# A change to a kernel

A Trainium2 kernel in Tile for eight cores. Each change is traced through the code before it is run; then its result is given, and at the end why.

## The reference

~~~python
import numpy as np
import jax
import jax.numpy as jnp
def _softmax(x, axis=-1):
    return jax.nn.softmax(x, axis=axis)
def _gelu(x):
    return jax.nn.gelu(x, approximate=True)
def _silu(x):
    return jax.nn.silu(x)
def _sigmoid(x):
    return jax.nn.sigmoid(x)
def _layernorm(x, axis=-1, eps=1e-05):
    m = jnp.mean(x, axis=axis, keepdims=True)
    v = jnp.var(x, axis=axis, keepdims=True)
    return (x - m) / jnp.sqrt(v + eps)
def _scatter_add(tgt, idx, src, axis=0):
    return tgt.at[idx].add(src)
def _segment_sum(src, seg, n):
    return jax.ops.segment_sum(src, seg, n)
kernel_name = 'mk_macaron_d1_jaxref_r4_72aa84'
def setup_float32(seed: int=0):
    np.random.seed(seed)
    _w = jnp.asarray
    def _L0_attn_setup():
        import jax, jax.numpy as jnp
        import numpy as np
        B, S, D = (2, 512, 512)
        N_HEADS, N_KV_HEADS = (16, 4)
        HEAD_DIM = D // N_HEADS
        def _apply_rope(xh, positions):
            Dh = xh.shape[-1]
            half = Dh // 2
            freqs = 1.0 / 10000.0 ** (jnp.arange(half, dtype=jnp.float32) / half)
            angles = positions[:, None].astype(jnp.float32) * freqs[None, :]
            cos, sin = (jnp.cos(angles), jnp.sin(angles))
            xp = xh.reshape(*xh.shape[:-1], half, 2)
            x0, x1 = (xp[..., 0], xp[..., 1])
            r0 = x0 * cos - x1 * sin
            r1 = x0 * sin + x1 * cos
            return jnp.stack([r0, r1], axis=-1).reshape(xh.shape)
        key = jax.random.key(0)
        ks = jax.random.split(key, 5)
        x = jax.random.normal(ks[0], (B, S, D), dtype=jnp.float32)
        W_q = jax.random.normal(ks[1], (D, D), dtype=jnp.float32) * 0.02
        W_k = jax.random.normal(ks[2], (D, N_KV_HEADS * HEAD_DIM), dtype=jnp.float32) * 0.02
        W_v = jax.random.normal(ks[3], (D, N_KV_HEADS * HEAD_DIM), dtype=jnp.float32) * 0.02
        W_o = jax.random.normal(ks[4], (D, D), dtype=jnp.float32) * 0.02
        return {'x': x, 'W_q': W_q, 'W_k': W_k, 'W_v': W_v, 'W_o': W_o}
    _L0_attn_in = _L0_attn_setup()
    def _L0_ffn_setup():
        import jax, jax.numpy as jnp
        import numpy as np
        def _sparsify_2to4(h):
            B, S, I = h.shape
            g = h.reshape(B, S, I // 4, 4)
            a = jnp.abs(g)
            _, idx = jax.lax.top_k(a, 2)
            pos = jnp.arange(4)
            mask = (pos == idx[..., 0:1]) | (pos == idx[..., 1:2])
            return (g * mask.astype(g.dtype)).reshape(B, S, I)
        key = jax.random.key(0)
        k1, k2, k3, k4 = jax.random.split(key, 4)
        B, S, H, I = (4, 512, 512, 2048)
        x = jax.random.normal(k1, (B, S, H), dtype=jnp.float32)
        w_gate = jax.random.normal(k2, (H, I), dtype=jnp.float32) / np.sqrt(H)
        w_up = jax.random.normal(k3, (H, I), dtype=jnp.float32) / np.sqrt(H)
        w_down = jax.random.normal(k4, (I, H), dtype=jnp.float32) / np.sqrt(I)
        return {'x': x, 'w_gate': w_gate, 'w_up': w_up, 'w_down': w_down}
    _L0_ffn_in = _L0_ffn_setup()
    _d = {'L0_attn_x': _L0_attn_in['x'], 'L0_attn_W_q': _L0_attn_in['W_q'], 'L0_attn_W_k': _L0_attn_in['W_k'], 'L0_attn_W_v': _L0_attn_in['W_v'], 'L0_attn_W_o': _L0_attn_in['W_o'], 'L0_ffn_w_gate': _L0_ffn_in['w_gate'], 'L0_ffn_w_up': _L0_ffn_in['w_up'], 'L0_ffn_w_down': _L0_ffn_in['w_down']}
    _x0 = _d['L0_attn_x']
    _d['L0_attn_x'] = jax.random.normal(jax.random.fold_in(jax.random.key(0), 1), (8, 512, 512), dtype=_x0.dtype)
    del _x0
    return _d
def reference_float32(L0_attn_x, L0_attn_W_q, L0_attn_W_k, L0_attn_W_v, L0_attn_W_o, L0_ffn_w_gate, L0_ffn_w_up, L0_ffn_w_down):
    def _L0_attn_ref(x, W_q, W_k, W_v, W_o):
        import jax, jax.numpy as jnp
        import numpy as np
        B, S, D = (2, 512, 512)
        N_HEADS, N_KV_HEADS = (16, 4)
        HEAD_DIM = D // N_HEADS
        def _apply_rope(xh, positions):
            Dh = xh.shape[-1]
            half = Dh // 2
            freqs = 1.0 / 10000.0 ** (jnp.arange(half, dtype=jnp.float32) / half)
            angles = positions[:, None].astype(jnp.float32) * freqs[None, :]
            cos, sin = (jnp.cos(angles), jnp.sin(angles))
            xp = xh.reshape(*xh.shape[:-1], half, 2)
            x0, x1 = (xp[..., 0], xp[..., 1])
            r0 = x0 * cos - x1 * sin
            r1 = x0 * sin + x1 * cos
            return jnp.stack([r0, r1], axis=-1).reshape(xh.shape)
        b, s, d = x.shape
        positions = jnp.arange(s)
        rep = N_HEADS // N_KV_HEADS
        Q = (x @ W_q).reshape(b, s, N_HEADS, HEAD_DIM).transpose(0, 2, 1, 3)
        K = (x @ W_k).reshape(b, s, N_KV_HEADS, HEAD_DIM).transpose(0, 2, 1, 3)
        V = (x @ W_v).reshape(b, s, N_KV_HEADS, HEAD_DIM).transpose(0, 2, 1, 3)
        Qr = _apply_rope(Q, positions)
        K_rep = jnp.tile(K, (1, rep, 1, 1))
        V_rep = jnp.tile(V, (1, rep, 1, 1))
        Kr = _apply_rope(K_rep, positions)
        scores = jnp.einsum('bhqd,bhkd->bhqk', Qr, Kr) / HEAD_DIM ** 0.5
        weights = jax.nn.softmax(scores, axis=-1)
        out = jnp.einsum('bhqk,bhkd->bhqd', weights, V_rep)
        out = out.transpose(0, 2, 1, 3).reshape(b, s, d)
        return out @ W_o
    def _L0_ffn_ref(x, w_gate, w_up, w_down):
        import jax, jax.numpy as jnp
        import numpy as np
        def _sparsify_2to4(h):
            B, S, I = h.shape
            g = h.reshape(B, S, I // 4, 4)
            a = jnp.abs(g)
            _, idx = jax.lax.top_k(a, 2)
            pos = jnp.arange(4)
            mask = (pos == idx[..., 0:1]) | (pos == idx[..., 1:2])
            return (g * mask.astype(g.dtype)).reshape(B, S, I)
        h = jax.nn.silu(jnp.einsum('bsh,hi->bsi', x, w_gate)) * jnp.einsum('bsh,hi->bsi', x, w_up)
        h_sparse = _sparsify_2to4(h)
        return jnp.einsum('bsi,ih->bsh', h_sparse, w_down)
    x = L0_attn_x
    x = x + 0.5 * _L0_ffn_ref(_layernorm(x, axis=-1), L0_ffn_w_gate, L0_ffn_w_up, L0_ffn_w_down)
    x = x + _L0_attn_ref(_layernorm(x, axis=-1), L0_attn_W_q, L0_attn_W_k, L0_attn_W_v, L0_attn_W_o)
    x = x + 0.5 * _L0_ffn_ref(_layernorm(x, axis=-1), L0_ffn_w_gate, L0_ffn_w_up, L0_ffn_w_down)
    return x
_drawn_inputs = setup_float32
def setup_float32(seed=0):
    import zlib
    import numpy as np
    out = dict(_drawn_inputs(seed))
    spreads = {}
    factors = {'L0_attn_W_q': 8.0, 'L0_attn_W_k': 8.0, 'L0_attn_W_v': 5.002, 'L0_attn_W_o': 5.093}
    for name, (base, spread) in spreads.items():
        noise = np.random.default_rng([zlib.crc32(name.encode()), seed]).standard_normal(out[name].shape)
        drawn = base * np.exp(spread * noise) if base else spread * noise
        out[name] = jnp.asarray(drawn.astype(out[name].dtype))
    for name, factor in factors.items():
        out[name] = (out[name] * factor).astype(out[name].dtype)
    return out
def setup_inputs():
    return {k: jnp.asarray(v).astype(jnp.bfloat16) for k, v in setup_float32(0).items()}
def reference(**inputs):
    out = reference_float32(**{k: v.astype(jnp.float32) for k, v in inputs.items()})
    return jax.tree.map(lambda v: v.astype(jnp.bfloat16), out)
~~~

## The kernel

This version passes the check below.

~~~python
import numpy as np
import concourse.bass as bass
from concourse import mybir
BF = mybir.dt.bfloat16
F16 = mybir.dt.float16
F32 = mybir.dt.float32
I16 = mybir.dt.int16
U16 = mybir.dt.uint16
Alu = mybir.AluOpType
Act = mybir.ActivationFunctionType
AX = mybir.AxisListType.X
D, S, I = 512, 512, 2048
EPS = 1e-5
def input_shard_spec():
    return {"L0_attn_x": (("core_a", "core_b", "hbm"), None, None)}
def _tables():
    half = 16
    freqs = 1.0 / 10000.0 ** (np.arange(half, dtype=np.float32) / half)
    ang = np.arange(S, dtype=np.float32)[:, None] * freqs[None, :]
    cos, sin = np.cos(ang).astype(np.float32), np.sin(ang).astype(np.float32)
    c = np.zeros((32, S), np.float32)
    s = np.zeros((32, S), np.float32)
    c[0::2], c[1::2] = cos.T, cos.T
    s[0::2], s[1::2] = -sin.T, sin.T
    swap = np.zeros((128, 128), np.float32)
    for i in range(128):
        swap[i, i ^ 1] = 1.0
    r = np.float32(32.0 ** -0.25)
    return np.tile(c, (4, 1)) * r, np.tile(s, (4, 1)) * r, swap, np.eye(128, dtype=np.float32)
def kernel(tc, ins, outs):
    nc = tc.nc
    x_in = ins["L0_attn_x"]
    out = outs[0]
    V, A, G, PE = nc.vector, nc.scalar, nc.gpsimd, nc.tensor
    const = tc.sbuf_pool(name="const", bufs=1)
    work = tc.sbuf_pool(name="work", bufs=2)
    psum = tc.psum_pool(name="psum", bufs=1)
    with const as cp, work as wp, psum as pp:
        head = tc.manual_schedule()
        head.__enter__()
        xb = [cp.tile([128, D], BF, name=f"xb{t}") for t in range(4)]
        xr = x_in[0].rearrange("(t p) d -> t p d", p=128)
        ctab, stab, swapm, eye = _tables()
        ident = cp.tile([128, 128], F16, name="ident")
        swp = cp.tile([128, 128], F16, name="swp")
        cos_t = cp.tile([128, S], F16, name="cos_t")
        sin_t = cp.tile([128, S], F16, name="sin_t")
        wg = [cp.tile([128, 4, 512], BF, name=f"wg{b}") for b in range(4)]
        wu = [cp.tile([128, 4, 512], BF, name=f"wu{b}") for b in range(4)]
        wd = [cp.tile([128, 4, 512], BF, name=f"wd{b}") for b in range(4)]
        wq = cp.tile([128, 4, 512], BF, name="wq")
        wk = cp.tile([128, 4, 128], BF, name="wk")
        wv = cp.tile([128, 4, 128], BF, name="wv")
        wo = cp.tile([128, 4, 512], BF, name="wo")
        gr = ins["L0_ffn_w_gate"].rearrange("(k p) i -> p k i", p=128)
        ur = ins["L0_ffn_w_up"].rearrange("(k p) i -> p k i", p=128)
        dr = ins["L0_ffn_w_down"].rearrange("(b p j) h -> b p j h", p=128, j=4)
        def ld_g(e, b):
            e.dma_start(out=wg[b][:], in_=gr[:, :, b * 512:(b + 1) * 512])
        def ld_u(e, b):
            e.dma_start(out=wu[b][:], in_=ur[:, :, b * 512:(b + 1) * 512])
        def ld_d(e, b):
            e.dma_start(out=wd[b][:], in_=dr[b])
        def ld_w(e, dst, name):
            e.dma_start(out=dst[:], in_=ins[name].rearrange("(k p) i -> p k i", p=128))
        sy, sc = nc.sync, nc.scalar
        sy.dma_start(out=xb[0][:], in_=xr[0])
        sc.dma_start(out=xb[1][:], in_=xr[1])
        G.dma_start(out=ident[:], in_=nc.inline_tensor(eye, name="eye_c")[:, :])
        ld_g(sy, 0)
        ld_u(sc, 0)
        sy.dma_start(out=xb[2][:], in_=xr[2])
        sy.dma_start(out=xb[3][:], in_=xr[3])
        ld_g(sy, 1)
        ld_u(sy, 1)
        ld_d(sy, 0)
        ld_g(sy, 2)
        ld_u(sy, 2)
        ld_d(sy, 1)
        ld_g(sy, 3)
        ld_u(sy, 3)
        ld_d(sy, 2)
        ld_d(sy, 3)
        ld_w(sy, wk, "L0_attn_W_k")
        ld_w(sy, wq, "L0_attn_W_q")
        ld_w(sy, wv, "L0_attn_W_v")
        ld_w(sy, wo, "L0_attn_W_o")
        G.dma_start(out=swp[:], in_=nc.inline_tensor(swapm, name="swap_c")[:, :])
        G.dma_start(out=cos_t[:], in_=nc.inline_tensor(ctab, name="cos_c")[:, :])
        G.dma_start(out=sin_t[:], in_=nc.inline_tensor(stab, name="sin_c")[:, :])
        two_eye = cp.tile([128, 128], BF, name="two_eye")
        G.dma_start(out=two_eye[:], in_=nc.inline_tensor(2.0 * eye, name="eye2_c")[:, :])
        nhalf = cp.tile([128, 1], F32, name="nhalf")
        G.memset(nhalf[:], -0.5)
        warm = cp.tile([128, 1], F32, name="warm")
        A.activation(warm[:], nhalf[:], Act.Silu)
        vv = cp.tile([128, 4, 4, 33], F16, name="vv")
        turn = [0]
        def bank(tag="sa"):
            return pp.tile([128, 512], F32, name="sa", tag="sa", bufs=6)
        def bank2():
            turn[0] = (turn[0] + 1) % 3
            tag = "sb" if turn[0] == 0 else "sa"
            return [bank(tag), bank(tag)]
        def acc_tile(i, shape):
            return pp.tile(shape, F32, name=f"acc{i}", tag=f"acc{i}", bufs=1)
        def ln_stats(src):
            st = wp.tile([128, 6], F32, name="bnst", tag="bnst", bufs=3)
            V.bn_stats(st[:], src)
            return src, st
        def ln_rstd(sv):
            src, st = sv
            mv = wp.tile([128, 2], F32, name="bnmv", tag="bnmv", bufs=3)
            rs = wp.tile([128, 2], F32, name="bnrs", tag="bnrs", bufs=3)
            V.bn_aggr(mv[:], st[:])
            V.tensor_scalar(rs[:, 0:1], mv[:, 1:2], EPS, None, Alu.add)
            G.tensor_tensor(rs[:, 1:2], rs[:, 0:1], nhalf[:], Alu.pow)
            return src, mv, rs
        def ln_norm(sv):
            src, mv, rs = sv
            xn = wp.tile([128, D], F16, name="xn", tag="xn", bufs=3)
            V.tensor_scalar(xn[:], src, mv[:, 0:1], rs[:, 1:2], Alu.subtract, Alu.mult)
            return xn
        def ln_a(*srcs, eps=EPS):
            st = [ln_stats(x)[1] for x in srcs]
            mv = wp.tile([128, 2, 2], F32, name="bnmv2", tag="bnmv2", bufs=2)
            rs = wp.tile([128, 2, 2], F32, name="bnrs2", tag="bnrs2", bufs=2)
            for i in range(2):
                V.bn_aggr(mv[:, i, :], st[i][:])
            V.tensor_scalar(rs[:, 0, :], mv[:, :, 1], eps, None, Alu.add)
            G.tensor_tensor(rs[:, 1, :], rs[:, 0, :], nhalf[:].to_broadcast([128, 2]), Alu.pow)
            return [ln_norm((x, mv[:, i, :], rs[:, :, i])) for i, x in enumerate(srcs)]
        def t_tile(tag="sa"):
            return pp.tile([128, 4, 128], F16, name="tp", tag="sa" if tag == "sb" else tag, bufs=1 if tag == "acc0" else 6)
        def ln_b(xn, dstT, t, tag="sa"):
            tp = t_tile(tag)
            for k in range(4):
                PE.transpose(tp[:, k, :], xn[:, k * 128:(k + 1) * 128], ident[:])
            A.copy(dstT[:, :, t * 128:(t + 1) * 128], tp[:])
        class Ffn:
            def __init__(self, xT, c0, n, tanh=False):
                self.xT, self.c0, self.n, self.tanh = xT, c0, n, tanh
                self.s, self.hs = {}, {}
            def mm(self, ps, w, b, j0, js):
                n = self.n
                lw = w[b][:].rearrange("p k (c j) -> p k j c", j=4)
                for j in js:
                    for k in range(4):
                        PE.matmul(ps[:, j * n:(j + 1) * n], lhsT=lw[:, k, j0 + j, :],
                                  rhs=self.xT[:, k, self.c0:self.c0 + n], start=(k == 0), stop=(k == 3))
            def gu(self, b):
                n, J = self.n, 512 // self.n
                s16 = wp.tile([128, 4, n], F16, name="s16", tag="s16", bufs=3)
                u16 = wp.tile([128, 4, n], F16, name="u16", tag="u16", bufs=2)
                for j0 in range(0, 4, J):
                    gp, up = bank2()
                    self.mm(gp, wg, b, j0, range(J))
                    A.activation(s16[:, j0:j0 + J, :], gp[:].rearrange("p (j n) -> p j n", j=J), Act.Silu)
                    self.mm(up, wu, b, j0, range(J))
                    A.copy(u16[:, j0:j0 + J, :], up[:].rearrange("p (j n) -> p j n", j=J))
                self.s[b] = s16, u16
            def gu_steps(self, b):
                n = self.n
                s16 = wp.tile([128, 4, n], F16, name="s16", tag="s16", bufs=3)
                u16 = wp.tile([128, 4, n], F16, name="u16", tag="u16", bufs=2)
                self.s[b] = s16, u16
                gp = bank("sb")
                gv = gp[:].rearrange("p (j n) -> p j n", j=4)
                self.mm(gp, wg, b, 0, (0, 1))
                yield 1
                self.mm(gp, wg, b, 0, (2, 3))
                if self.tanh:
                    t16 = wp.tile([128, 4, n], F16, name="t16", tag="t16", bufs=1)
                    g16 = wp.tile([128, 4, n], F16, name="g16", tag="g16", bufs=1)
                    self.t16 = t16
                    A.activation(t16[:], gv, Act.Tanh, scale=0.5)
                    A.copy(g16[:], gv)
                    V.tensor_scalar(t16[:], t16[:], 1.0, None, Alu.add)
                    G.tensor_tensor(t16[:], t16[:], g16[:], Alu.mult)
                else:
                    A.activation(s16[:], gv, Act.Silu)
                yield 1
                up = bank("sb")
                self.mm(up, wu, b, 0, (0, 1))
                yield 1
                self.mm(up, wu, b, 0, (2, 3))
                A.copy(u16[:], up[:].rearrange("p (j n) -> p j n", j=4))
                if self.tanh:
                    G.tensor_tensor(s16[:], t16[:], u16[:], Alu.mult)
                yield 1
            def sp(self, b, hmul=None):
                for _ in self.sp_steps(b, hmul):
                    pass
            def sp_steps(self, b, hmul=None):
                n = self.n
                s16, u16 = self.s.pop(b)
                if self.tanh:
                    h = s16
                else:
                    h = wp.tile([128, 4, n], F16, name="h", tag="h", bufs=2)
                    V.tensor_tensor(h[:], s16[:], u16[:], Alu.mult)
                ab = wp.tile([128, 7, n], F16, name="ab", tag="ab", bufs=2)
                V.tensor_single_scalar(ab[:, 0:4, :].bitcast(U16), h[:].bitcast(U16), 0x7FFF, Alu.bitwise_and)
                V.tensor_scalar(ab[:, 4:7, :].bitcast(I16), ab[:, 0:3, :].bitcast(I16), 1, None, Alu.add)
                yield 1
                mx = wp.tile([128, 2, 2, n], F16, name="mx", tag="mx", bufs=1)
                V.tensor_tensor(mx[:, 0], ab[:, 2:5:2, :], ab[:, 3:6:2, :], Alu.max)
                V.tensor_tensor(mx[:, 1], ab[:, 2:5:2, :], ab[:, 3:6:2, :], Alu.min)
                yield 1
                th = wp.tile([128, 2, 2, n], F16, name="th", tag="th", bufs=1)
                a0 = ab[:, 1:5, :]
                pr = bass.AP(a0.tensor, a0.offset, [list(a0.ap[0]), [2 * n, 2], [3 * n, 2], [1, n]])
                def bc(i):
                    return mx[:, i].unsqueeze(2).to_broadcast([128, 2, 2, n])
                V.tensor_tensor(th[:], pr, bc(0), Alu.min)
                yield 1
                V.tensor_tensor(th[:], th[:], bc(1), Alu.max)
                mk = wp.tile([128, 4, n], F16, name="mk", tag="mk", bufs=2)
                V.tensor_tensor(mk[:], ab[:, 0:4, :], th[:].rearrange("p a b n -> p (a b) n"), Alu.is_ge)
                hs = wp.tile([128, 4, n], F16, name="hs", tag="hs", bufs=4)
                (hmul or G).tensor_tensor(hs[:], mk[:], h[:], Alu.mult)
                self.hs[b] = hs
                yield 1
            def dn(self, b, accs, res=None):
                hs = self.hs.pop(b)
                for tt, acc in enumerate(accs):
                    if b == 0 and res is not None:
                        PE.matmul(acc[:], lhsT=two_eye[:], rhs=res[tt][:], start=True, stop=False)
                    for j in range(4):
                        PE.matmul(acc[:], lhsT=hs[:, j, tt * 128:(tt + 1) * 128], rhs=wd[b][:, j, :],
                                  start=(b == 0 and j == 0 and res is None), stop=(b == 3 and j == 3))
        x1 = [cp.tile([128, D], F16, name=f"x1_{t}") for t in range(4)]
        x2 = [cp.tile([128, D], F32, name=f"x2_{t}") for t in range(4)]
        xT1 = cp.tile([128, 4, S], F16, name="xT1")
        xT2 = cp.tile([128, 4, S], F16, name="xT2")
        xT3 = xT1
        qT = [cp.tile([128, S], F16, name=f"qT{m}") for m in range(4)]
        kz = [cp.tile([128, S], F16, name=f"kz{g}") for g in range(4)]
        def rope_proj(dst, lw, c0):
            n = 256
            ps = bank()
            for k in range(4):
                PE.matmul(ps[:, 0:n], lhsT=lw(k), rhs=xT2[:, k, c0:c0 + n], start=(k == 0), stop=(k == 3))
            q16 = wp.tile([128, n], F16, name="q16", tag="q16", bufs=4)
            A.copy(q16[:], ps[:, 0:n])
            return q16, dst, c0
        def rope_fin(st):
            q16, dst, c0 = st
            n = 256
            ps = bank("sb")
            PE.matmul(ps[:, 0:n], lhsT=swp[:], rhs=q16[:], start=True, stop=True)
            t1 = wp.tile([128, n], F16, name="t1", tag="t1", bufs=2)
            t2 = wp.tile([128, n], F16, name="t2", tag="t2", bufs=2)
            G.tensor_tensor(t1[:], q16[:], cos_t[:, c0:c0 + n], Alu.mult)
            if dst is None and c0 > 0:
                V.tensor_tensor(t2[:], ps[:, 0:n], sin_t[:, c0:c0 + n], Alu.mult)
                for g in range(4):
                    r = slice(32 * g, 32 * g + 32)
                    V.tensor_tensor(kz[g][r, c0:c0 + n], t1[r, :], t2[r, :], Alu.add)
                return
            A.copy(t2[:], ps[:, 0:n])
            G.tensor_tensor(t2[:], t2[:], sin_t[:, c0:c0 + n], Alu.mult)
            if dst is None:
                G.tensor_tensor(t2[:], t2[:], t1[:], Alu.add)
                for g in range(4):
                    r = slice(32 * g, 32 * g + 32)
                    A.copy(kz[g][r, c0:c0 + n], t2[r, :])
            else:
                G.tensor_tensor(dst[:, c0:c0 + n], t1[:], t2[:], Alu.add)
        def k_proj(half):
            return rope_proj(None, lambda k: wk[:, k, :], half * 256)
        def q_proj(half, m):
            return rope_proj(qT[m], lambda k: wq[:, k, m * 128:(m + 1) * 128], half * 256)
        def v_proj(t):
            ps = bank()
            for k in range(4):
                PE.matmul(ps[:, 0:128], lhsT=xT2[:, k, t * 128:(t + 1) * 128], rhs=wv[:, k, :], start=(k == 0), stop=(k == 3))
            A.copy(vv[:, t, :, 0:32], ps[:, 0:128].rearrange("p (g d) -> p g d", g=4))
        def two():
            return [acc_tile(i, [128, 512]) for i in range(2)]
        def emit1(t0, acc):
            for i in range(2):
                V.scalar_tensor_tensor(x1[t0 + i][:], acc[i][:], 0.5, xb[t0 + i][:], Alu.mult, Alu.add)
            return ln_a(x1[t0][:], x1[t0 + 1][:])
        fa, fb = Ffn(xT1, 0, 256), Ffn(xT1, 256, 256)
        xn = ln_a(xb[0][:], xb[1][:])
        for t in range(2):
            ln_b(xn[t], xT1, t)
        fa.gu(0)
        xn = ln_a(xb[2][:], xb[3][:])
        for g in range(4):
            G.memset(kz[g][:], 0.0)
        G.memset(vv[:], 1.0)
        head.__exit__(None, None, None)
        fa.sp(0)
        for t in range(2):
            ln_b(xn[t], xT1, 2 + t)
        fa.gu(1)
        fa.sp(1)
        fa.gu(2)
        acc = two()
        fa.dn(0, acc)
        fa.sp(2)
        fa.gu(3)
        fa.dn(1, acc)
        fa.sp(3)
        fb.gu(0)
        fa.dn(2, acc)
        fb.sp(0)
        fb.gu(1)
        fa.dn(3, acc)
        xn = emit1(0, acc)
        fb.sp(1)
        fb.gu(2)
        acc = two()
        fb.dn(0, acc, xb[2:4])
        fb.sp(2)
        fb.gu(3)
        A.activation(warm[:], fb.s[3][0][:, 3, 255:256], Act.Exp)
        fb.dn(1, acc)
        for t in range(2):
            ln_b(xn[t], xT2, t)
        fb.sp(3, V)
        kp = k_proj(0)
        qp = [q_proj(0, m) for m in range(2)]
        fb.dn(2, acc)
        rope_fin(kp)
        v_proj(0)
        v_proj(1)
        with tc.manual_schedule(engines={mybir.EngineType.DVE, mybir.EngineType.Pool, mybir.EngineType.PE}):
            fb.dn(3, acc)
            xn = ln_a(acc[0][:], acc[1][:], eps=4.0 * EPS)
            for i in range(2):
                A.activation(x1[2 + i][:], acc[i][:], Act.Copy, scale=0.5)
            rope_fin(qp[0])
            rope_fin(qp[1])
            for t in range(2):
                ln_b(xn[t], xT2, 2 + t)
            kp = k_proj(1)
            v_proj(2)
            rope_fin(kp)
            v_proj(3)
        pend, av, o16 = {}, {}, {}
        cur = {}
        GROUP = 99
        def score(t, m, g):
            if g == 0:
                cur["p"] = wp.tile([128, 4, 512], F16, name="p16", tag="p16", bufs=3)
                cur["n"] = wp.tile([128, 4], F32, name="nm", tag="nm", bufs=4)
            p16, nm = cur["p"], cur["n"]
            tok = slice(t * 128, (t + 1) * 128)
            if 4 * t + m < GROUP:
                ps = bank()
                PE.matmul(ps[:], lhsT=qT[m][:, tok], rhs=kz[g][:], start=True, stop=True)
            else:
                if g == 0:
                    cur["s"] = [bank() for _ in range(4)]
                    for i in range(4):
                        r = slice(32 * i, 32 * i + 32)
                        PE.matmul(cur["s"][i][:], lhsT=qT[m][r, tok], rhs=kz[i][r, :], start=True, stop=True)
                ps = cur["s"][g]
            V.tensor_reduce(nm[:, g:g + 1], ps[:], AX, Alu.max, negate=True)
            A.activation(p16[:, g, :], ps[:], Act.Exp, bias=nm[:, g:g + 1])
            if g == 3:
                pT = wp.tile([128, 16, 128], F16, name="pT", tag="pT", bufs=3)
                nc.sync.dma_start_transpose(pT[:], p16[:].rearrange("p g k -> p (g k)"))
                pend[t, m] = pT
        def av_steps(t, m):
            if m == 0:
                o16[t] = wp.tile([128, 16, 32], F16, name="o16", tag="o16", bufs=2)
            if m % 2 == 0:
                av[0] = acc_tile(1, [128, 8, 33])
            a = av[0]
            pT = pend.pop((t, m))
            for g in range(4):
                for kt in range(4):
                    PE.matmul(a[:, 4 * (m % 2) + g, :], lhsT=pT[:, 4 * g + kt, :], rhs=vv[:, kt, g, :],
                              start=(kt == 0), stop=(kt == 3))
                if g < 3:
                    yield 1
            if m % 2 == 1:
                rc = wp.tile([128, 8], F32, name="rc", tag="rc", bufs=2)
                V.reciprocal(rc[:], a[:, :, 32])
                V.tensor_tensor(o16[t][:, 4 * m - 4:4 * m + 4, :], a[:, :, 0:32],
                                rc[:].unsqueeze(2).to_broadcast([128, 8, 32]), Alu.mult)
            yield 1
        def fin_steps(t):
            tag = ("sb", "acc0", "sa", "sa")[t]
            tp = t_tile(tag)
            of = o16.pop(t)[:].rearrange("p h d -> p (h d)")
            for k in range(4):
                PE.transpose(tp[:, k, :], of[:, k * 128:(k + 1) * 128], ident[:])
            oT = wp.tile([128, 4, 128], F16, name="oT", tag="oT", bufs=2)
            A.copy(oT[:], tp[:])
            yield 1
            yield 1
            ps = acc_tile(0, [128, 512]) if tag == "acc0" else bank(tag)
            PE.matmul(ps[:], lhsT=ident[:], rhs=x1[t][:], start=True, stop=False)
            for k in range(4):
                PE.matmul(ps[:], lhsT=oT[:, k, :], rhs=wo[:, k, :], start=False, stop=(k == 3))
            yield 1
            A.copy(x2[t][:], ps[:])
            sv = x2[t][:], ln_stats(ps[:])[1]
            yield 1
            sv = ln_rstd(sv)
            yield 1
            xn = ln_norm(sv)
            yield 1
            ln_b(xn, xT3, t, "sa" if t else "sb")
        def q_steps(half, m):
            qp = q_proj(half, m)
            yield 1
            rope_fin(qp)
        yb = xb
        every = [cp.tile([128, 8, D], BF, name=f"every{t}") for t in range(4)]
        f2 = [Ffn(xT3, t * 128, 128, tanh=(t < 2)) for t in range(4)]
        acc2 = {}
        def emit2(t):
            V.scalar_tensor_tensor(yb[t][:], acc2[t][:], 0.25 if f2[t].tanh else 0.5, x2[t][:], Alu.mult, Alu.add)
        def fdn(t, b):
            if b == 0:
                acc2[t] = acc_tile(1 if t == 3 else 0, [128, 512])
            f2[t].dn(b, [acc2[t]])
            if b == 3:
                emit2(t)
        LAG = 2
        FIRST = 4 * (LAG + 6) + 2
        live, spq, dnq, at = [], [], [], {}
        def start(sub, g):
            at.setdefault(sub, []).append(g)
        def dn_steps(i):
            t, b = divmod(i, 4)
            if b == 0:
                acc2[t] = acc_tile(1 if t == 2 else 0, [128, 512])
            hs = f2[t].hs.pop(b)
            for j in range(4):
                PE.matmul(acc2[t][:], lhsT=hs[:, j, :], rhs=wd[b][:, j, :],
                          start=(b == 0 and j == 0), stop=(b == 3 and j == 3))
                if j < 3:
                    yield 1
            if b == 3:
                yield 1
                emit2(t)
                done.append(t)
        done = []
        for s in range(16):
            start(4 * (s + LAG) + (2 if s % 2 else 3), av_steps(s // 4, s % 4))
        for t in range(4):
            start(16 * t + 27, fin_steps(t))
        for m in (2, 3):
            start(3 * m - 6, q_steps(0, m))
        for m in range(4):
            start(8 + 6 * m, q_steps(1, m))
        for u in range(16):
            start(FIRST + 4 * u, f2[u // 4].gu_steps(u % 4))
        sp_at = {FIRST + 4 * u + (8 if u < 8 else 4): u for u in range(7)}
        for u in range(7, 16):
            sp_at[FIRST + 4 * u + (7 if u == 7 else 5)] = u
        def run_sub(i):
            if i < 64:
                score(i // 16, i // 4 % 4, i % 4)
            live.extend(at.pop(i, []))
            if i in sp_at:
                u = sp_at.pop(i)
                spq.append((u, f2[u // 4].sp_steps(u % 4, V if u >= 8 else None)))
            for g in list(live):
                if not next(g, 0):
                    live.remove(g)
            for _ in range(len(spq)):
                u, g = spq[0]
                if not next(g, 0):
                    spq.pop(0)
                    dnq.append((i + 2 if u < 8 else i + 1, dn_steps(u)))
                    if not spq:
                        break
            if dnq and dnq[0][0] <= i and not next(dnq[0][1], 0):
                dnq.pop(0)
        OPEN = 84
        pool_order = tc.manual_schedule(engines={mybir.EngineType.Pool})
        for i in range(OPEN):
            if i == 50:
                pool_order.__enter__()
            run_sub(i)
            if i == FIRST + 32:
                A.activation(warm[:], f2[1].t16[:, 3, 127:128], Act.Silu)
        orr = out.rearrange("r (t p) d -> t p r d", p=128)
        with tc.collective(replica_groups=[list(range(8))], shared_outs=[e[:] for e in every], sems=4) as cc:
            incs = {}
            def send(t):
                incs[t] = cc.remote_dma_broadcast_einops(every[t][:], yb[t][:], remote_sem=cc.sems[t], repeat="R p f -> S p R f")
            def recv(t):
                cc.wait_inc(cc.sems[t], incs[t], acquire=[every[t][:]])
                nc.sync.dma_start(out=orr[t], in_=every[t][:])
            i, got = OPEN, {}
            while at or live or spq or dnq or sp_at:
                run_sub(i)
                for t in done:
                    if t not in incs:
                        send(t)
                        got[t] = i + 5
                for t in list(got):
                    if got[t] <= i and t < 3:
                        recv(t)
                        got.pop(t)
                i += 1
            for t in range(4):
                if t not in incs:
                    send(t)
            for t in sorted(set(got) | {3}):
                recv(t)
        pool_order.__exit__(None, None, None)
~~~

## The check

Each version is built for the chip and then run in the instruction-level simulator with its race detector on. The run must end, and the outputs must be finite and agree with the reference within bounds. A version can fail by a data race, a semaphore race, a deadlock, NaN or inf, wrong values, a read of memory that it has not written, or a refusal by the build. The simulator fills memory that was never written with NaN and refuses most reads of bytes that still belong to an earlier tile. Tile gives a tile its slot at its first write; tiles of one tag take their slots in the order in which the code first writes them, while other ready work may be reordered; a deadlock over slots is found when the kernel is built.

## Change 1, to the kernel above

~~~diff
--- before.py
+++ after.py
@@ -376,7 +376,7 @@
                 for kt in range(4):
                     PE.matmul(a[:, 4 * (m % 2) + g, :], lhsT=pT[:, 4 * g + kt, :], rhs=vv[:, kt, g, :],
                               start=(kt == 0), stop=(kt == 3))
-                if g < 3:
+                if g < 3 and (t, m) != (0, 3):
                     yield 1
             if m % 2 == 1:
                 rc = wp.tile([128, 8], F32, name="rc", tag="rc", bufs=2)
@@ -393,7 +393,8 @@
             oT = wp.tile([128, 4, 128], F16, name="oT", tag="oT", bufs=2)
             A.copy(oT[:], tp[:])
             yield 1
-            yield 1
+            if t:
+                yield 1
             ps = acc_tile(0, [128, 512]) if tag == "acc0" else bank(tag)
             PE.matmul(ps[:], lhsT=ident[:], rhs=x1[t][:], start=True, stop=False)
             for k in range(4):
@@ -424,7 +425,7 @@
             if b == 3:
                 emit2(t)
         LAG = 2
-        FIRST = 4 * (LAG + 6) + 2
+        FIRST = 29
         live, spq, dnq, at = [], [], [], {}
         def start(sub, g):
             at.setdefault(sub, []).append(g)
@@ -444,9 +445,9 @@
                 done.append(t)
         done = []
         for s in range(16):
-            start(4 * (s + LAG) + (2 if s % 2 else 3), av_steps(s // 4, s % 4))
+            start(21 if s == 3 else 4 * (s + LAG) + (1 if s % 2 else 2), av_steps(s // 4, s % 4))
         for t in range(4):
-            start(16 * t + 27, fin_steps(t))
+            start(16 * t + (25 if t else 22), fin_steps(t))
         for m in (2, 3):
             start(3 * m - 6, q_steps(0, m))
         for m in range(4):
@@ -475,7 +476,7 @@
                         break
             if dnq and dnq[0][0] <= i and not next(dnq[0][1], 0):
                 dnq.pop(0)
-        OPEN = 84
+        OPEN = 80
         pool_order = tc.manual_schedule(engines={mybir.EngineType.Pool})
         for i in range(OPEN):
             if i == 50:
~~~

### Trace

1. Hunks in order.
 - `av_steps`: `if g < 3 and (t, m) != (0, 3)` puts all sixteen matmuls of (0,3) in one step, on tag `acc1`.
 - `fin_steps`: the second bare `yield 1` now runs only for t > 0. It moves the `ps` matmuls, `x2`, and the `ln_b` write of `xT3`.
 - `FIRST`: 34 becomes 29, which moves `gu_steps`, `sp_at` and, through them, `dnq`.
 - `start` of `av_steps`: each goes one sub earlier (s=3 at 21).
 - `start` of `fin_steps`: 27+16t becomes 22 for t=0 and 25+16t for the others.
 - `OPEN`: 84 becomes 80, which moves the collective's opening.
 
2. `av_steps` timing. Score s ends at sub 4s+3 and sets `pend[t, m]`. The new starts are 10, 13, 18, 21, 26, 29, and so on up to s=14 at 66 and s=15 at 69. The earliest slack is 10 against 3 for s=0, so the pop finds its key. s=0 runs 10, 11, 12, 13 and s=1 starts at 13. `live` keeps start order, so g=3 of s=0 is emitted before g=0 of s=1, in the same tile `av[0]`. Each group runs its four kt to the end before the next `start=True`. The Trainium skill's PSUM page says a first matmul clears the bank's written-bits and not its data, so finished columns survive. Closed.

3. (0,3) at 21: does `av[0]` still hold the (0,2) columns? s=2 runs 18 to 21 and is ahead in `live`. All of (0,3) follows at 21, then `V.reciprocal` and the `o16` write. `fin_steps(0)` begins at 22 and pops `o16[0]`, complete at 21. For t=1, s=7 starts at 37 and writes `o16` at 40, with fin at 41. For t=3, s=15 ends at 72 and fin is at 73. All in order.

4. `acc0`: fin(1) takes it for `tp` at 41 and for `ps` at 43, read at 44 by `A.copy(x2[t][:], ps[:])` and `ln_stats(ps[:])`. `sp_at` for u=0 is 29+8=37; its yields fall at 37 to 40, it ends at 41, and the entry is (43, dn_steps(0)). So at 43 `acc_tile(0, ...)` for `acc2[0]` is created and first written in code before the `ps` reads of 44. Does this deadlock? The slot frees after those two reads, which depend on `ps` matmuls already emitted at 43. The new matmul is not among their inputs, and PE is under no manual schedule here (Pool's begins at 50). It waits and then proceeds.

5. `acc1`: `dn_steps(8)` takes it for t=2 while s=15 uses it up to 72. Trips of `dnq`: u0 43–46, u1 47–50, u2 51–54, u3 55–59 with `emit2`, u4 60–63, u5 64–67, u6 68–71, u7 72–76. `spq` steps its head len(spq) times, so u8 finishes sp at 71 and is ready at 72, but the queue is busy until 76. Its first write is at 77, after 72. Closed.

6. `xT3` producers against consumers, t=0. `fin_steps(0)`: 22 `tp`, 23 `ps` (no extra yield), 24 `x2` and stats, 25 `ln_rstd`, 26 `ln_norm`, 27 `ln_b(xn, xT3, 0)`. `gu_steps` of u=0 starts at FIRST = 29 and reads `self.xT[:, k, 0:128]`. The write comes two subs earlier. In order.

7. The same for t=1: does the producer still come first? `fin_steps(1)` starts at 41: 41 `tp`, 42 the extra yield, 43 `ps`, 44 `x2`, 45 `ln_rstd`, 46 `ln_norm`, 47 `ln_b(xn, xT3, 1)`. The line `start(FIRST + 4 * u, f2[u // 4].gu_steps(u % 4))` is unchanged, so u=4 (t=1, b=0) starts at 29+16 = 45. At 45 it emits `self.mm(gp, wg, b, 0, (0, 1))` and at 46 the (2, 3) half, both with `rhs=self.xT[:, k, 128:256]`. Those columns are rewritten only at 47. Before the change the pair was ln_b 49 and gu 50, so the new numbers cross over.

8. What do those matmuls read? `xT3 = xT1`, and `xT1` columns 128:256 were written by the opening `ln_b(xn[t], xT1, t)` from the first layer norm. The bytes are written, finite and of the same tile, so nothing is refused. Tile orders accesses as the code emits them, so the ln_b write waits for the reads: no race, but the gate is formed from the first layer norm. The up matmuls start at 47; fin(1) joined `live` at 41 and runs before u=4 within that sub, so they get the new columns.

9. The other tiles. t=2: fin 57, ln_b 63, against u=8 at 61. t=3: fin 73, ln_b 79, against u=12 at 77. Both have the same two-sub inversion. So in three of four token tiles, the gate of block b=0 (512 of 2048 hidden channels) is silu of the wrong projection. The right input is the norm of x after an FFN and an attention with enlarged `W_v` and `W_o`, which is far from the norm of x. The 2:4 mask also follows the wrong values.

10. Remaining places. `warm` at FIRST+32 = 61 reads `f2[1].t16`, set by u=7 at 57–58, so it exists. `ln_rstd` on Pool for t=2 falls at 61, under manual Pool order; its input `rs` comes from DVE work emitted before it. In `OPEN` = 80, `done` already holds 0 (59) and 1 (76); both are sent on the loop's first trip, with `got` = 85. t=2 follows and t=3 is received at the end. Each `send` follows its `emit2`. Closed.

11. Weighing: steps 2 to 6 and 10 close. Step 7 is a program-order fault and holds on every schedule: a matmul reads `xT3` before the code writes the new columns. It raises no race, NaN or refusal. The forecast is finite outputs that are wrong for token tiles 1 to 3, by a quarter of the gate channels of the second FFN.

Verdict before the run: it gives wrong values (chance of passing: 4 in 100).

### Result

The version gave wrong values.

~~~text
AssertionError: relative error 3.403328e-02 > 2e-2
assert 0.0340332820358552 < 0.02
~~~

## Trying a fix

Steps 7 and 9 found it: error 3.403328e-02 over 2e-2 comes from gates at 29+16t and 30+16t reading `xT3` before `ln_b` at 31+16t. `FIRST = 29` exposed it. Starting `fin_steps` at 24+16t without its bare yield supplies the columns and keeps the earlier FFN.

~~~diff
--- before.py
+++ after.py
@@ -394,6 +394,4 @@
             A.copy(oT[:], tp[:])
             yield 1
-            if t:
-                yield 1
             ps = acc_tile(0, [128, 512]) if tag == "acc0" else bank(tag)
             PE.matmul(ps[:], lhsT=ident[:], rhs=x1[t][:], start=True, stop=False)
@@ -448,5 +446,5 @@
             start(21 if s == 3 else 4 * (s + LAG) + (1 if s % 2 else 2), av_steps(s // 4, s % 4))
         for t in range(4):
-            start(16 * t + (25 if t else 22), fin_steps(t))
+            start(16 * t + (24 if t else 22), fin_steps(t))
         for m in (2, 3):
             start(3 * m - 6, q_steps(0, m))
~~~

For t > 0 `ln_b` falls at 29+16t. `live` holds `fin_steps` ahead of `gu_steps`, so the gate reads the new columns. At 24+16t the last `av_steps` also stands first, so `o16[t]` is complete. On `acc0`, fin(1) reads `ps` at 42, before `dn_steps(0)` at 43. The remaining risk is a slot wait under Pool order from 50; six `sa` slots make it small. Chance of passing: 92 in 100.

The patched version passed the check.

The pass confirms that both edits together close the fault in the simulator; the patched version was not run on a chip. The patch cures the fault and keeps `FIRST = 29`. It gives up the sub between the `oT` copy and the `ps` matmuls for t > 0. For t > 0 no whole sub of margin is left: `ln_b` and the first gate matmuls share one, ordered only by their places in `live`. Neither edit was tested alone.

## Why change 1 failed

The rule comes from the code and the description of Tile: dependencies follow the order in which accesses are traced, so a read traced before a rewrite of the same bytes gets the old data. Before the change `ln_b` came one sub ahead of the gate: 33+16t against 34+16t. The dependency is wrong in the program itself, so a chip would compute the same wrong gate values (not run).

The trace in hindsight. The forecast was right. Step 7 decided it, and its numbers and those of step 9 recount correctly. The result settles step 4's doubt over `acc0`, where `acc2[0]` is first written at 43, before the `ps` reads emitted at 44: the kernel built and ran. That close, "It waits and then proceeds", leaned on the builder's behaviour. In the patched version the crossing is gone: `ps` is read at 42 and the first `dn_steps` matmul still comes at 43. That the wrong gate would matter enough was a judgement in step 9; the measured error is about 1.7 times the bound.

To carry over. When start offsets of interleaved generators change, compute for every tile index the sub of the producer's last step (`ln_b` here) and of the consumer's first read, and within one sub their order in `live`: a step dropped only for t=0 leaves the other tiles late, and a reused buffer such as `xT3 = xT1` then yields stale finite data.
